# A change to a kernel

A Trainium2 kernel in raw Bass. Each change is traced through the code before it is run; then its result is given, and at the end why.

## The inputs

From the reference program:

~~~python
kernel_name = 'mk_macaron_d1_jaxref_r4_1f1334'
~~~

The reference program's inputs, by name, type and shape:

~~~text
L0_attn_x: float32 [8, 1024, 256]
L0_attn_Wa: float32 [256, 64]
L0_attn_ba: float32 [64]
L0_attn_Wb: float32 [256, 64]
L0_attn_bb: float32 [64]
L0_attn_Wc: float32 [256, 64]
L0_attn_bc: float32 [64]
L0_attn_Wd: float32 [256, 256]
L0_attn_bd: float32 [256]
L0_attn_Wy: float32 [64, 256]
L0_attn_by: float32 [256]
L0_ffn_ln_gamma: float32 [256]
L0_ffn_ln_beta: float32 [256]
L0_ffn_fc1_q: int32 [256, 1024]
L0_ffn_fc1_scales: float32 [2, 1024]
L0_ffn_fc1_bias: float32 [1024]
L0_ffn_fc2_q: int32 [1024, 256]
L0_ffn_fc2_scales: float32 [8, 256]
L0_ffn_fc2_bias: float32 [256]
~~~

## The kernel

This version passes the check below. Parts that the changes do not touch are left out, as marked.

~~~python
from contextlib import ExitStack
import concourse.bass as bass
from concourse import mybir
ALU = mybir.AluOpType
ACT = mybir.ActivationFunctionType
AX = mybir.AxisListType
F32 = mybir.dt.float32
F32R = mybir.dt.float32r
I32 = mybir.dt.int32
P = 128
TILE = 512
SUB = TILE // P
LAG = 4
WIDE = 4096.0
EPS = 1e-5
ZERO_POINT = 128.0
def macaron_kernel(nc, x, wa, ba, wb, bb, wc, bc, wd, bd, wy, by, gamma, beta,
                   q1, s1, b1, q2, s2, b2, out):
    B, S, D = x.shape
    N = wa.shape[1]
    F = q1.shape[1]
    NT = B * S // TILE
    KC = D // P
    FC = F // P
    PAIRS = (NT - 6) // 2
    NATIVE = 2
    SPLIT = FC - NATIVE
    SUMS = SPLIT + 1
    BANKS = (((1, 1, 2, 1, 0, 2, 1, 0), (0, 0, 0, 2, 1, 0, 2, 1)),
             ((2, 2, 1, 2, 0, 1, 2, 0), (0, 0, 0, 1, 2, 0, 1, 2)))
    STATISTICS_AT = (4, 5)
    RESIDUAL_AT = 1
    RSQRT_AT = 2
    NORMALISE_AT = ((6, 7), (5, 6), (5, 6))
    TURN_AT = ((4, 5), (1, 3), (0, 2))
    TURN_OUT_AT = ((((0, 0), 5), ((0, 1), 5), ((1, 0), 6), ((1, 1), 6)),
                   (((0, 0), 2), ((0, 1), 3), ((1, 0), 4), ((1, 1), 4)),
                   (((0, 0), 1), ((0, 1), 2), ((1, 0), 2), ((1, 1), 3)))
    LOWER_PART_AT = ((6, 7), (4, 5), (3, 4))
    WARM_UP = (20, 10)
    TURN_BACK_AT = (5, 6)
    ADD_AT = (5, 6)
    assert KC == 2 and 2 * N == P and S == 2 * TILE and FC == 8 and NT % 2 == 0
    assert s1.shape[0] == KC and s2.shape[0] == FC
    x_view = x.rearrange("b s d -> (b s) d").rearrange("(t a p) d -> p t a d", p=P, a=SUB)
    out_view = out.rearrange("b s d -> (b s) d").rearrange("(t a p) d -> p t a d", p=P, a=SUB)
    R_S1, R_B1 = 0, KC * FC
    R_S2 = R_B1 + FC
    R_B2 = R_S2 + FC * KC
    R_GAMMA = R_B2 + KC
    R_BETA = R_GAMMA + KC
    R_AB = R_BETA + KC
    R_C = R_AB + 1
    ROWS = R_C + 1
    with ExitStack() as ctx:
        def sb(name, shape, dt=F32):
            return ctx.enter_context(nc.sbuf_tensor(name, shape, dt))
        def sem(name):
            return ctx.enter_context(nc.semaphore(name))
# ... lines 60 to 62 left out
        q1_sb = sb("q1_sb", [P, KC, F], F32R)
# ... lines 64 to 66 left out
        w2_full = sb("w2_full", [P, NATIVE, D])
# ... lines 68 to 71 left out
        wc_parts = sb("wc_parts", [P, KC, 2, N], F32R)
        wy_hi = sb("wy_hi", [P, D], F32R)
        wy_lo = sb("wy_lo", [P, D], F32R)
        bias_parts = sb("bias_parts", [P, 2, D], F32R)
        ones = sb("ones", [P, P], F32R)
        rows = sb("rows", [ROWS, P])
        cols = sb("cols", [P, ROWS])
        ident = sb("ident", [P, P])
# ... lines 80 to 100 left out
        s2_wide = z_acc[:, 0, :, :].rearrange("p k n -> p (k n)")[:, 0:NATIVE * D].rearrange(
            "p (g d) -> p g d", g=NATIVE)
# ... lines 103 to 111 left out
        bias_raw = sb("bias_raw", [P, 2, D])
        wy_raw = sb("wy_raw", [P, D])
        wc_raw = sb("wc_raw", [P, KC, N])
        ps_fc1 = ctx.enter_context(nc.psum_tensor("ps_fc1", [P, 2, KC, TILE], F32))
        ps_z = ctx.enter_context(nc.psum_tensor("ps_z", [P, 3, TILE], F32))
        ps_tr = ctx.enter_context(nc.psum_tensor("ps_tr", [P, TILE], F32))
# ... lines 118 to 120 left out
        ps_c = ps_z[:, 1, :]
        ps_mix = ps_fc1
        x_loaded = [sem("x_loaded_even"), sem("x_loaded_odd")]
        x_half_loaded = sem("x_half_loaded")
        rows_zero = sem("rows_zero")
        rows_loaded = sem("rows_loaded")
        mixer_rows_loaded = sem("mixer_rows_loaded")
        q1_loaded = [sem(f"q1_loaded{k}") for k in range(KC)]
        q2_loaded = [sem(f"q2_loaded{k}") for k in range(KC)]
        mixer_loaded = sem("mixer_loaded")
        ident_zero = sem("ident_zero")
        consts_ready = sem("consts_ready")
        rows_turned = sem("rows_turned")
        cols_ready = sem("cols_ready")
        q1_ready = sem("q1_ready")
        q2_ready = sem("q2_ready")
        s2_loaded = sem("s2_loaded")
        w2_int_ready = sem("w2_int_ready")
        w2_ready = sem("w2_ready")
# ... lines 140 to 145 left out
        mixer_rounded = sem("mixer_rounded")
        mixer_ready = sem("mixer_ready")
# ... lines 148 to 153 left out
        xhat_ready = sem("xhat_ready")
# ... lines 155 to 184 left out
        def col(r):
            return cols[:, r:r + 1]
        def wait(eng, signal, count):
            if type(count) is not int or count > 0:
                eng.wait_ge(signal, count)
        def native(g):
            return g < NATIVE
        def added_after(g):
            return max(g - NATIVE + 2, 1)
        def split_count(ff, g):
            return SPLIT * ff + (g - NATIVE)
        def split_slot(g, par):
            return (g - NATIVE + SPLIT * par) % 4
        def slot_free(step, g):
            return 2 * step - (6 if g - 4 >= NATIVE else 2 * (FC - SPLIT) + 6)
        def bank_of(g, n, par):
            return ps_z[:, BANKS[par][n][g], :]
        def filled_before(bank, g, n, ff, par):
            here = [(j, m) for j in range(FC) for m in range(KC)]
            before = here[:here.index((g, n))] if g < FC else here
            for back, uses, p in ((0, before, par), (1, here, 1 - par)):
                for j, m in reversed(uses):
                    if BANKS[p][m][j] == bank:
                        return m, SUMS * (ff - back) + added_after(j)
        def mix_bank(t, par, half):
            if type(t) is int and t == NT - 1:
                return ps_z[:, half, :]
            return ps_mix[:, par, half, :]
        halves = (range(0, SUB // 2), range(SUB // 2, SUB))
        q2_halves = (slice(0, FC // 2), slice(FC // 2, FC))
        def over_tiles(eng, tile):
            tile(0, 0, 0, 3)
            tile(1, 1, 1, 3)
            with eng.Fori(0, PAIRS) as i:
                tile(2 * i + 2, 0, 2, 3)
                tile(2 * i + 3, 1, 2, 3)
            for behind in (3, 2, 1, 0):
                tile(NT - 1 - behind, 1 - behind % 2, 2, behind)
        def each_tile(tile):
            for t in range(NT):
                tile(t, t % 2, min(t, 2), min(NT - 1 - t, 3))
        block = ctx.enter_context(nc.Block())
        @block.sync
        def _(sp):
            sp.dma_start(resid[:, 0, 0:2, :], x_view[:, 0, 0:2, :]).then_inc(x_half_loaded, 16)
            sp.dma_start(resid[:, 0, 2:4, :], x_view[:, 0, 2:4, :]).then_inc(x_loaded[0], 16)
            for k in range(KC):
                sp.dma_start(q1_int[:, k, :], q1[k * P:(k + 1) * P, :]).then_inc(q1_loaded[k], 16)
            q2_view = q2.rearrange("(g p) d -> p g d", p=P)
            for k, part in enumerate(q2_halves):
                sp.dma_start(q2_int[:, part, :], q2_view[:, part, :]).then_inc(q2_loaded[k], 16)
            sp.dma_start(s2_wide, s2[0:NATIVE, :].rearrange("(o g) d -> o g d", o=1).broadcast_to(
                [P, NATIVE, D])).then_inc(s2_loaded, 16)
            sp.dma_start(resid[:, 1, :, :], x_view[:, 1, :, :]).then_inc(x_loaded[1], 16)
            for par in range(2):
                sp.wait_ge(x_loaded[par], 16)
                sp.dma_start(resid[:, 2 + par, :, :], x_view[:, 2 + par, :, :]).then_inc(x_loaded[par], 16)
            for dst, src in ((wab_sb[:, :, 0:N], wa), (wab_sb[:, :, N:2 * N], wb), (wc_raw[:, :, :], wc),
                             (wd_sb[:, :, :], wd)):
                sp.dma_start(dst, src.rearrange("(k p) n -> p k n", p=P)).then_inc(mixer_loaded, 16)
            sp.wait_ge(raw_zero, 1)
            for at in (0, N):
                sp.dma_start(wy_raw[at:at + N, :], wy).then_inc(mixer_loaded, 16)
            for at in (0, 32):
                for i, v in enumerate((by, bd)):
                    bias = v.rearrange("(a b n) -> a b n", a=1, b=1).broadcast_to([1, 2, D])
                    sp.dma_start(bias_raw[at + i:at + i + 1, :, :], bias).then_inc(mixer_loaded, 16)
            with sp.Fori(0, NT // 2 - 2) as i:
                for par in range(2):
                    sp.wait_ge(x_loaded[par], 16 * i + 32)
                    sp.dma_start(resid[:, 2 * i + (4 + par), :, :],
                                 x_view[:, 2 * i + (4 + par), :, :]).then_inc(x_loaded[par], 16)
            with sp.Fori(0, NT - 1) as t:
                sp.wait_ge(ffn_added, 2 * t + (2 * NT + 2))
                sp.dma_start(out_view[:, t, :, :], resid[:, t, :, :]).then_inc(stored, 16)
            for half in range(2):
                blocks = slice(2 * half, 2 * half + 2)
                sp.wait_ge(ffn_added, 4 * NT - 1 + half)
                sp.dma_start(out_view[:, NT - 1, blocks, :], resid[:, NT - 1, blocks, :]).then_inc(stored, 16)
            sp.wait_ge(stored, 16 * NT + 16)
        @block.gpsimd
        def _(pool):
            nc.gpsimd.memset(rows[:, :], 0.0).then_inc(rows_zero, 1)
            nc.gpsimd.memset(ident[:, :], 0.0).then_inc(ident_zero, 1)
            pool.wait_ge(ident_zero, 1)
            nc.gpsimd.affine_select(out=ident[:, :], in_=ident[:, :], compare_op=ALU.not_equal, fill=1.0,
                                    base=0, pattern=[[-1, P]], channel_multiplier=1).then_inc(consts_ready, 1)
            pool.wait_ge(consts_ready, 1)
            nc.gpsimd.memset(minus_half[:, :, :], -0.5).then_inc(consts_ready, 1)
            pool.wait_ge(consts_ready, 2)
            nc.gpsimd.memset(bias_raw[:, :, :], 0.0).then_inc(raw_zero, 1)
            for v, r, at in ((ba, R_AB, 0), (bb, R_AB, N), (bc, R_C, N)):
                pool.dma_start(rows[r:r + 1, at:at + N],
                               v.rearrange("(a n) -> a n", a=1)).then_inc(mixer_rows_loaded, 16)
            def rsqrt(ln, twice):
                pool.wait_ge(aggr_done, ln + 1)
                wait(pool, xhat_ready, ln)
                n = 2 if twice else 1
                if twice:
                    nc.gpsimd.tensor_scalar(var_terms[:, 0, :], mean_var[:, :, 1], 1.0 + EPS, EPS * EPS,
                                            ALU.mult, ALU.add)
                    nc.gpsimd.tensor_scalar(var_terms[:, 1, :], mean_var[:, :, 1], 4.0, 4.0 * EPS,
                                            ALU.mult, ALU.add)
                else:
                    nc.gpsimd.tensor_scalar(var_terms[:, 0, :], mean_var[:, :, 1], 1.0, EPS, ALU.mult, ALU.add)
                nc.gpsimd.tensor_scalar(neg_mean[:, :], mean_var[:, :, 0], -1.0, 0.0, ALU.mult,
                                        ALU.add).then_inc(terms_ready, 1)
                pool.wait_ge(terms_ready, ln + 1)
                nc.gpsimd.tensor_tensor(rstd[:, 0:n, :], var_terms[:, 0:n, :], minus_half[:, 0:n, :],
                                        ALU.pow).then_inc(rstd_ready, 1)
                pool.wait_ge(rstd_ready, ln + 1)
                if twice:
                    nc.gpsimd.tensor_scalar(res_scale[:, :], rstd[:, 1, :], 1.0, 1.0, ALU.mult, ALU.add)
                means = neg_mean[:, :].rearrange("p (o a) -> p o a", o=1).broadcast_to([P, n, SUB])
                nc.gpsimd.tensor_tensor(shift[:, 0:n, :], rstd[:, 0:n, :], means, ALU.mult).then_inc(shift_ready, 1)
            def normalise(ln, t, blocks=range(SUB)):
                if blocks[0] == 0:
                    pool.wait_ge(shift_ready, ln + 1)
                    wait(pool, turned, 2 * ln)
                for a in blocks:
                    last = nc.gpsimd.tensor_scalar(xhat[:, a, :], resid[:, t, a, :], rstd[:, 0, a:a + 1],
                                                   shift[:, 0, a:a + 1], ALU.mult, ALU.add)
                if blocks[-1] == SUB - 1 or ln == 0:
                    last.then_inc(xhat_ready, 1)
            def residual(ln, t, blocks=range(SUB)):
                if blocks[0] == 0:
                    pool.wait_ge(xhat_ready, ln + 1)
                    if ln == 0:
                        pool.wait_ge(xhat_half_ready, 1)
                for a in blocks:
                    last = nc.gpsimd.tensor_scalar(resid[:, t, a, :], resid[:, t, a, :], res_scale[:, a:a + 1],
                                                   shift[:, 1, a:a + 1], ALU.mult, ALU.add)
                if blocks[-1] == SUB - 1:
                    last.then_inc(resid_scaled, 1)
            def h_low(ln, ff, par, c):
                pool.wait_ge(h_hi_ready, 2 * ff + (c + 1))
                wait(pool, fc1_done, FC * ff - FC)
                nc.gpsimd.tensor_tensor(h_lo[:, par, c, :], h_full[:, c, :], h_hi[:, par, c, :].bitcast(F32),
                                        ALU.subtract).then_inc(h_ready, 1)
            def g_low(ff, g, par):
                if native(g):
                    return
                step, slot = FC * ff + g, split_slot(g, par)
                pool.wait_ge(g_hi_ready, step + 1)
                wait(pool, fc2_done, slot_free(step, g))
                nc.gpsimd.tensor_tensor(g_lo[:, slot, :], g_full[:, g % 2, :], g_hi[:, slot, :].bitcast(F32),
                                        ALU.subtract).then_inc(g_ready, 1)
            def xn_low(t, par, c):
                pool.wait_ge(turned_out, 2 * t + (2 * NT + c + 1))
                nc.gpsimd.tensor_tensor(xn_lo[:, par, c, :], xn[:, par, c, :], xn_hi[:, par, c, :].bitcast(F32),
                                        ALU.subtract).then_inc(xn_ready, 1)
            def cs_low(t, par):
                pool.wait_ge(cs_hi_ready, t + 1)
                if t == NT - 2:
                    pool.wait_ge(resid_scaled, NT + 1)
                elif t == NT - 1:
                    pool.wait_ge(h_ready, 2 * NT + 2)
                else:
                    pool.wait_ge(xn_ready, 2 * t + 4)
                nc.gpsimd.tensor_tensor(cs_parts[N:2 * N, par, :], cs_full, cs_parts[0:N, par, :].bitcast(F32),
                                        ALU.subtract).then_inc(cs_lo_ready, 1)
                pool.wait_ge(cs_lo_ready, t + 1)
            def feed_forward(ff0, ln0):
                def tile(t, par, before, behind):
                    ff, ln = t + ff0, t + ln0
                    lower_at, normalise_at = LOWER_PART_AT[before], NORMALISE_AT[before]
                    for f in range(FC):
                        if f >= 1:
                            g_low(ff, f - 1, par)
                        elif before:
                            g_low(ff - 1, FC - 1, 1 - par)
                        else:
                            rsqrt(ln0 + 1, True)
                            normalise(ln0 + 1, 1)
                        if f in lower_at:
                            if behind >= 1:
                                h_low(ln + 1, ff + 1, 1 - par, lower_at.index(f))
                            elif ff0 == 0:
                                xn_low(0, 0, lower_at.index(f))
                        if behind >= 2 or ff0 == 0:
                            t2, twice = (t + 2, True) if behind >= 2 else (1 - behind, False)
                            if f == RSQRT_AT:
                                rsqrt(ln + 2, twice)
                            if f in normalise_at:
                                normalise(ln + 2, t2, halves[normalise_at.index(f)])
                        if behind >= 1 and f == RESIDUAL_AT:
                            residual(ln + 1, t + 1)
                if ff0 == 0:
                    rsqrt(ln0, True)
                    normalise(ln0, 0, halves[0])
                    residual(ln0, 0)
                    for c in range(KC):
                        h_low(ln0, ff0, 0, c)
                    pool.wait_ge(s2_loaded, 16)
                    pool.wait_ge(w2_int_ready, 1)
                    nc.gpsimd.tensor_tensor(w2_full[:, :, :], w2_full[:, :, :], s2_wide,
                                            ALU.mult).then_inc(w2_ready, 1)
                each_tile(tile)
                g_low(ff0 + NT - 1, FC - 1, 1)
            feed_forward(0, 0)
            def mixer_tile(t, par, before, behind):
                if before:
                    cs_low(t - 1, 1 - par)
# ... lines 388 to 400 left out
        def _(act):
# ... lines 402 to 404 left out
                     (s2.rearrange("g (n p) -> (g n) p", p=P), R_S2, FC * KC),
                     (b2.rearrange("(n p) -> n p", p=P), R_B2, KC),
                     (gamma.rearrange("(k p) -> k p", p=P), R_GAMMA, KC),
                     (beta.rearrange("(k p) -> k p", p=P), R_BETA, KC)]
            for src, r, n in small:
                act.dma_start(rows[r:r + n, :], src).then_inc(rows_loaded, 16)
            act.wait_ge(consts_ready, 2)
            nc.scalar.activation(silu_table[:, :], minus_half[:, 0, 0:1], ACT.Silu)
            act.wait_ge(rows_turned, 1)
            nc.scalar.activation(cols[:, :], ps_tr2[:, 0:ROWS], ACT.Copy).then_inc(cols_ready, 1)
            for k in range(KC):
                act.wait_ge(q1_loaded[k], 16)
                nc.scalar.activation(q1_sb[:, k, :], q1_int[:, k, :], ACT.Copy,
                                     bias=-ZERO_POINT).then_inc(q1_ready, 1)
            act.wait_ge(cols_ready, 1)
            def affine(ln, ff, par, c, outs=(0, 1), bank=ps_tr):
                if 0 in outs:
                    act.wait_ge(turned, 2 * ln + (c + 1))
                    wait(act, h_ready, 2 * ff + (c - 1))
                    nc.scalar.activation(h_full[:, c, :], bank[:, :], ACT.Identity, bias=col(R_BETA + c),
                                         scale=col(R_GAMMA + c)).then_inc(turned_out, 1)
                if 1 in outs:
                    act.wait_ge(turned_out, 2 * ln + (c + 1))
                    wait(act, fc1_done, FC * ff - FC)
                    nc.scalar.activation(h_hi[:, par, c, :], h_full[:, c, :], ACT.Copy).then_inc(h_hi_ready, 1)
            def normalise(ln, t, blocks, signal):
                act.wait_ge(shift_ready, ln + 1)
                wait(act, turned, 2 * ln)
                for a in blocks:
                    last = nc.scalar.activation(xhat[:, a, :], resid[:, t, a, :], ACT.Identity,
                                                bias=shift[:, 0, a:a + 1], scale=rstd[:, 0, a:a + 1])
                last.then_inc(signal, 1)
            def first_group(step, f):
                act.wait_ge(fc1_done, step + 1)
                wait(act, y_ready, step - 1)
                nc.scalar.activation(u_sb[:, f % 2, :], ps_fc1[:, f % 2, 0, :], ACT.Identity,
                                     bias=col(R_B1 + f), scale=col(R_S1 + f)).then_inc(u_ready, 1)
            def first_sum(ff, par):
                for n in range(KC):
                    act.wait_ge(fc2_done, 2 * (FC * ff + (NATIVE - 1)) + (n + 1))
                    wait(act, back_done, 2 * ff - 2)
                    nc.scalar.activation(z_acc[:, par, n, :], bank_of(NATIVE - 1, n, par), ACT.Identity,
                                         bias=col(R_B2 + n)).then_inc(z_added[n], 1)
# ... lines 448 to 459 left out
            def turn_out(t, par, c, outs=(0, 1), bank=ps_tr):
                if 0 in outs:
                    act.wait_ge(turned, 2 * t + (2 * NT + c + 1))
                    nc.scalar.activation(xn[:, par, c, :], bank[:, :], ACT.Copy)
                if 1 in outs:
                    if type(t) is int and t < 2:
                        act.wait_ge(fc1_done, FC * (NT - 1 + t))
                    nc.scalar.activation(xn_hi[:, par, c, :], bank[:, :], ACT.Copy).then_inc(turned_out, 1)
            def feed_forward(ff0, ln0):
                def tile(t, par, before, behind):
                    ff, ln = t + ff0, t + ln0
                    for f in range(FC):
                        first_group(FC * ff + f, f)
                        if f >= 1:
                            silu(ff, f - 1, par)
                        elif before:
                            silu(ff - 1, FC - 1, 1 - par)
                        for (c, rounded), at in TURN_OUT_AT[before]:
                            if at != f:
                                continue
                            if behind:
                                affine(ln + 1, ff + 1, 1 - par, c, (rounded,))
                            elif ff0 == 0:
                                turn_out(0, 0, c, (rounded,))
                        if f - LAG == NATIVE - 1:
                            first_sum(ff, par)
                if ff0 == 0:
                    normalise(ln0, 0, halves[1], xhat_half_ready)
                    for c in range(KC):
                        affine(ln0, ff0, 0, c, bank=(ps_tr, ps_tr2)[c])
                    for k in range(KC):
                        act.wait_ge(q2_loaded[k], 16)
                    nc.scalar.activation(w2_full[:, :, :], q2_int[:, 0:NATIVE, :], ACT.Copy,
                                         bias=-ZERO_POINT).then_inc(w2_int_ready, 1)
                    nc.scalar.activation(q2_sb[:, :, :], q2_int[:, NATIVE:FC, :], ACT.Copy,
                                         bias=-ZERO_POINT).then_inc(q2_ready, 1)
                over_tiles(act, tile)
                silu(ff0 + NT - 1, FC - 1, 1)
            feed_forward(0, 0)
            def mixer_tile(t, par, before, behind):
                act.wait_ge(ab_done, t + 1)
                nc.scalar.activation(a_sb[:, par, :], ps_ab[0:N, :], ACT.Sigmoid,
                                     bias=cols[0:N, R_AB:R_AB + 1]).then_inc(a_ready, 1)
                nc.scalar.activation(b_sb[:, par, :], ps_ab[N:2 * N, :], ACT.Identity,
                                     bias=cols[N:2 * N, R_AB:R_AB + 1]).then_inc(b_ready, 1)
                act.wait_ge(c_done, t + 1)
                nc.scalar.activation(c_part, ps_c[N:2 * N, :], ACT.Identity,
                                     bias=cols[N:2 * N, R_C:R_C + 1]).then_inc(c_part_ready, 1)
                for c in range(KC) if before else ():
                    if behind:
# ... lines 510 to 519 left out
                wait(act, mix_done, 2 * t - 2)
                nc.scalar.activation(cs_parts[0:N, par, :], cs_full, ACT.Copy).then_inc(cs_hi_ready, 1)
            for c in range(KC):
                turn_out(1, 1, c)
# ... lines 524 to 526 left out
        def _(dve):
            def statistics(t, blocks=range(SUB)):
                for a in blocks:
                    last = nc.vector.bn_stats(stats[:, a, :], resid[:, t, a, :])
                if blocks[-1] == SUB - 1:
                    last.then_inc(stats_done, 1)
            def variance(ln):
                dve.wait_ge(stats_done, ln + 1)
                wait(dve, terms_ready, ln)
                nc.vector.memset(wait_holder[:, :], 0.0)
                for a in range(SUB):
                    last = nc.vector.bn_aggr(mean_var[:, a, :], stats[:, a, :])
                last.then_inc(aggr_done, 1)
            def second_group(step, f):
                dve.wait_ge(u_ready, step + 1)
                wait(dve, g_hi_ready, step - 3)
                nc.vector.scalar_tensor_tensor(out=y_sb[:, f % 4, :], in0=ps_fc1[:, f % 2, 1, :],
                                               scalar=col(R_S1 + FC + f), in1=u_sb[:, f % 2, :],
                                               op0=ALU.mult, op1=ALU.add).then_inc(y_ready, 1)
            def add_group(ff, g, par, parts=range(KC)):
                for n in parts if not native(g) else ():
                    dve.wait_ge(fc2_done, 2 * (FC * ff + g) + (n + 1))
                    dve.wait_ge(z_added[n], SUMS * ff + (added_after(g) - 1))
                    z = z_acc[:, par, n, :]
                    nc.vector.scalar_tensor_tensor(out=z, in0=bank_of(g, n, par), scalar=col(R_S2 + KC * g + n),
                                                   in1=z, op0=ALU.mult, op1=ALU.add).then_inc(z_added[n], 1)
            def add_ffn(ff, t, half, bank=back_banks[0]):
                dve.wait_ge(back_done, 2 * ff + (half + 1))
                dve.wait_ge(resid_scaled, ff + 1)
                part = resid[:, t, 2 * half:2 * half + 2, :]
                nc.vector.scalar_tensor_tensor(out=part, in0=bank.rearrange("p (a d) -> p a d", a=2),
                                               scalar=0.25, in1=part, op0=ALU.mult,
                                               op1=ALU.add).then_inc(ffn_added, 1)
            def feed_forward(ff0, ln0):
                def tile(t, par, before, behind):
                    ff, ln = t + ff0, t + ln0
                    for f in range(FC):
                        here = f >= LAG
                        group = (ff if here else ff - 1, (f - LAG) % FC, par if here else 1 - par)
                        if before or here:
                            add_group(*group, range(1))
                        second_group(FC * ff + f, f)
                        if before or here:
                            add_group(*group, range(1, KC))
                        if ff0 and not before and f == 1:
                            for half in range(2):
                                add_mixer(NT - 1, 1, half)
                        if ff0 == 0 and f == STATISTICS_AT[0]:
                            prepare_mixer(behind)
                        if not before and f == 3:
                            if ff0 == 0:
                                dve.wait_ge(x_loaded[0], 32)
                            statistics(2)
                            variance(ln0 + 2)
                        if (behind >= 3 or ff0 == 0) and f in STATISTICS_AT:
                            if behind >= 3 and ff0 == 0 and f == STATISTICS_AT[0]:
                                dve.wait_ge(x_loaded[1 - par], 8 * t + (32 if par == 0 else 40))
                            if not before and f == STATISTICS_AT[0]:
                                dve.wait_ge(aggr_done, ln0 + 3)
                            statistics(t + 3 if behind >= 3 else 2 - behind, halves[STATISTICS_AT.index(f)])
                            if f == STATISTICS_AT[1]:
                                variance(ln + 3)
                        if before and f in ADD_AT:
                            add_ffn(ff - 1, t - 1, ADD_AT.index(f))
                if ff0 == 0:
                    dve.wait_ge(consts_ready, 1)
                    nc.vector.tensor_scalar(ones[:, :], ident[:, :], 0.0, 1.0, ALU.mult, ALU.add)
                    dve.wait_ge(x_half_loaded, 16)
                    statistics(0, halves[0])
                    dve.wait_ge(x_loaded[0], 16)
                    statistics(0, halves[1])
                    variance(ln0)
                    for k in range(KC):
                        largest_of(k, q1_int[:, k, :], q1_loaded[k])
                    for k, part in enumerate(q2_halves):
                        largest_of(KC + k, q2_int[:, part, :].rearrange("p g d -> p (g d)"), q2_loaded[k])
                    find_width()
                    dve.wait_ge(x_loaded[1], 16)
                    statistics(1)
                    variance(ln0 + 1)
                over_tiles(dve, tile)
                end = ff0 + NT
                for f in range(LAG):
                    add_group(end - 1, FC + f - LAG, 1)
                for half in range(2):
                    add_ffn(end - 1, NT - 1, half, back_banks[half if ff0 else 0])
            def prepare_mixer(behind):
                if behind == 3:
                    return
                if behind == 2:
                    dve.wait_ge(mixer_loaded, 16 * 10)
                    nc.vector.tensor_copy(wc_parts[:, :, 0, :], wc_raw[:, :, :])
                    nc.vector.tensor_copy(wy_hi[:, :], wy_raw[:, :])
                    nc.vector.tensor_copy(bias_parts[:, :, :], bias_raw[:, :, :]).then_inc(mixer_rounded, 1)
                    return
                dve.wait_ge(mixer_rounded, 1)
                if behind == 1:
                    nc.vector.tensor_tensor(wc_parts[:, :, 1, :], wc_raw[:, :, :],
                                            wc_parts[:, :, 0, :].bitcast(F32), ALU.subtract)
                    nc.vector.tensor_tensor(wy_lo[:, :], wy_raw[:, :], wy_hi[:, :].bitcast(F32), ALU.subtract)
                    return
                nc.vector.tensor_tensor(bias_parts[32:34, :, :], bias_raw[32:34, :, :],
                                        bias_parts[32:34, :, :].bitcast(F32),
                                        ALU.subtract).then_inc(mixer_ready, 1)
            def add_mixer(t, par, half):
                dve.wait_ge(mix_done, 2 * t + (half + 1))
                part = resid[:, t, 2 * half:2 * half + 2, :]
                nc.vector.tensor_tensor(part, mix_bank(t, par, half).rearrange("p (a d) -> p a d", a=2), part,
                                        ALU.add).then_inc(mix_added, 1)
            def largest_of(i, q, loaded):
                dve.wait_ge(loaded, 16)
                nc.vector.tensor_reduce(out=largest[:, i:i + 1], in_=q, axis=AX.X, op=ALU.max,
                                        apply_absolute_value=True).then_inc(largest_found, 1)
            def find_width():
                dve.wait_ge(largest_found, 4)
# ... lines 642 to 651 left out
                with dve.If(wide > 0):
                    dve.wait_ge(q1_ready, KC)
                    dve.wait_ge(q2_ready, 1)
                    dve.wait_ge(w2_int_ready, 1)
                    chunks = [(q1_low[:, k, :], q1_sb[:, k, :], q1_int[:, k, :]) for k in range(KC)]
                    chunks += [(q2_low[:, :, :], q2_sb[:, :, :], q2_int[:, NATIVE:FC, :])]
                    for i, (low, high, whole) in enumerate(chunks):
# ... lines 659 to 661 left out
                        nc.vector.tensor_tensor(low, whole.bitcast(F32), high.bitcast(F32),
                                                ALU.subtract).then_inc(wide_ready, 1)
            feed_forward(0, 0)
            def scan(t, par):
                dve.wait_ge(b_ready, t + 1)
                nc.vector.scalar_tensor_tensor(out=drive[:, par, :], in0=a_sb[:, par, :], scalar=1.0,
                                               in1=b_sb[:, par, :], op0=ALU.subtract,
                                               op1=ALU.mult).then_inc(drive_ready, 1)
                dve.wait_ge(drive_ready, t + 1)
                nc.vector.tensor_tensor_scan(state[:, par, :], a_sb[:, par, :], drive[:, par, :],
                                             state[:, 0, TILE - 1:TILE] if par else 0.0,
                                             ALU.mult, ALU.subtract).then_inc(state_ready, 1)
            def mixer_tile(t, par, before, behind):
                twice = behind < 2
# ... lines 676 to 681 left out
                dve.wait_ge(c_part_ready, t + 1)
                nc.vector.tensor_tensor(c_sum, ps_c[0:N, :], c_part, ALU.add).then_inc(c_sum_ready, 1)
                if not before:
                    scan(t, par)
# ... lines 686 to 690 left out
                wait(dve, cs_lo_ready, t)
                nc.vector.tensor_tensor(cs_full, c_sb[:, par, :], state[:, par, :], ALU.mult).then_inc(cs_ready, 1)
            over_tiles(dve, mixer_tile)
            feed_forward(NT, 2 * NT)
        @block.tensor
        def _(pe):
            pe.wait_ge(consts_ready, 1)
            pe.wait_ge(rows_loaded, 16 * 6)
            pe.wait_ge(mixer_rows_loaded, 16 * 3)
            nc.tensor.transpose(ps_tr2[:, 0:ROWS], rows[:, :], ident[0:ROWS, 0:ROWS]).then_inc(rows_turned, 1)
            def turn(ln, c, bank=ps_tr, banks=1):
                pe.wait_ge(xhat_ready, ln + 1)
                wait(pe, turned_out, 2 * ln + (c - banks + 1))
                for a in range(SUB):
                    last = nc.tensor.transpose(bank[:, a * P:(a + 1) * P], xhat[:, a, c * P:(c + 1) * P],
                                               ident[:, :])
                last.then_inc(turned, 1)
            def products(out, pairs, start=True, stop=True):
                for i, (w, v) in enumerate(pairs):
                    last = nc.tensor.matmul(out, w, v, start=start and i == 0, stop=stop and i == len(pairs) - 1)
                return last
            def fc1(step, ff, f, par):
                if f == 0:
                    pe.wait_ge(h_ready, 2 * ff + 2)
                wait(pe, y_ready, step - 1)
                for k in range(KC):
                    last = products(ps_fc1[:, f % 2, k, :],
                                    [(w[:, k, f * P:(f + 1) * P], h[:, par, k, :])
                                     for w in q1_parts for h in (h_hi, h_lo)])
                last.then_inc(fc1_done, 1)
            def fc2(ff, g, par):
                if native(g):
                    if type(ff) is int and ff == 0 and g == 0:
                        pe.wait_ge(w2_ready, 1)
                    pe.wait_ge(g_hi_ready, FC * ff + (g + 1))
                else:
                    pe.wait_ge(g_ready, split_count(ff, g) + 1)
                for n in range(KC):
                    if g == 0 or not native(g):
                        chunk, count = filled_before(BANKS[par][n][g], g, n, ff, par)
                        wait(pe, z_added[chunk], count)
                    at = slice(n * P, (n + 1) * P)
                    if native(g):
                        last = nc.tensor.matmul(bank_of(g, n, par), w2_full[:, g, at], g_native[:, g, :],
                                                start=g == 0, stop=g == NATIVE - 1)
                    else:
                        last = products(bank_of(g, n, par), [(w[:, g - NATIVE, at], v[:, split_slot(g, par), :])
                                                             for w in q2_parts for v in (g_hi, g_lo)])
                    last.then_inc(fc2_done, 1)
            def turn_back(ff, par, half, turns, bank=back_banks[0]):
                for n in range(KC):
                    pe.wait_ge(z_added[n], SUMS * ff + SUMS)
                pe.wait_ge(turned_out, turns)
                wait(pe, ffn_added, 2 * ff + (half if bank is back_banks[0] else 0))
                for a in range(2):
                    at = (2 * half + a) * P
# ... lines 747 to 750 left out
            def feed_forward(ff0, ln0):
                def tile(t, par, before, behind):
                    ff, ln = t + ff0, t + ln0
                    for f in range(FC):
                        fc1(FC * ff + f, ff, f, par)
                        if ff0 and not before and f == LAG:
                            pe.wait_ge(mix_added, 2 * NT)
                        if f >= LAG:
                            fc2(ff, f - LAG, par)
                        elif before:
                            fc2(ff - 1, FC + f - LAG, 1 - par)
                        if (behind or ff0 == 0) and f in TURN_AT[before]:
                            if f == TURN_AT[before][0]:
                                wait(pe, ffn_added, 2 * ff - 2)
                            turn(ln + 1, TURN_AT[before].index(f))
                        if ff0 and not before and f == 1:
                            y_products(NT - 1, 1)
                        if before and f in TURN_BACK_AT:
                            turn_back(ff - 1, 1 - par, TURN_BACK_AT.index(f),
                                      2 * ln + (4 if behind or ff0 == 0 else 2))
                over_tiles(pe, tile)
                end = ff0 + NT
                for f in range(LAG):
                    fc2(end - 1, FC + f - LAG, 1)
                    if ff0 == 0 and f < 2:
                        if f == 0:
                            pe.wait_ge(mixer_ready, 1)
                            pe.wait_ge(turned_out, 2 * NT + 2)
                            pe.wait_ge(y_ready, FC * NT - 1)
                        d_products(0, 0, f)
                        if f == 0:
                            pe.wait_ge(ffn_added, 2 * NT - 2)
                        turn(NT + 1, f)
                if ff0:
                    for half in range(2):
                        turn_back(end - 1, 1, half, 6 * NT, back_banks[half])
            def d_products(t, par, half):
                nc.tensor.matmul(mix_bank(t, par, half), ones[:, :],
                                 bias_parts[:, :, :].rearrange("p b d -> p (b d)"), start=True, stop=False,
                                 skip_group_check=True)
                for a in range(2):
                    at = (2 * half + a) * P
                    for k in range(KC):
                        nc.tensor.matmul(mix_bank(t, par, half)[:, a * D:(a + 1) * D], xn[:, par, k, at:at + P],
                                         wd_sb[:, k, :], start=False, stop=False, skip_group_check=True)
            def y_products(t, par):
                pe.wait_ge(cs_lo_ready, t + 1)
                for a in range(SUB):
                    for w in (wy_hi, wy_lo):
                        mm = nc.tensor.matmul(mix_bank(t, par, a // 2)[:, (a % 2) * D:(a % 2 + 1) * D],
                                              cs_parts[:, par, a * P:(a + 1) * P], w[:, :], start=False,
                                              stop=a % 2 == 1 and w is wy_lo, skip_group_check=True)
                    if a % 2:
                        mm.then_inc(mix_done, 1)
            def wait_bank(bank):
                chunk, count = filled_before(bank, FC, 0, NT - 1, 1)
                pe.wait_ge(z_added[chunk], count)
            def mixer_tile(t, par, before, behind):
                pe.wait_ge(turned_out, 2 * t + (2 * NT + 2))
# ... lines 810 to 838 left out
                    y_products(t - 1, 1 - par)
            def program():
                feed_forward(0, 0)
                over_tiles(pe, mixer_tile)
                pe.wait_ge(mix_added, 2 * NT - 2)
                feed_forward(NT, 2 * NT)
            def warm_up(count):
                for _ in range(count):
                    nc.tensor.matmul(ps_fc1[:, 0, 0, 0:P], ident[:, :], ident[:, :], start=True, stop=True)
            warm_up(WARM_UP[0])
            pe.wait_ge(cols_ready, 1)
            pe.wait_ge(xhat_half_ready, 1)
            for c in range(KC):
                turn(0, c, (ps_tr, ps_tr2)[c], 2)
            warm_up(WARM_UP[1])
            pe.wait_ge(largest_found, 5)
            nc.tensor.transpose(ps_z[0:1, 0, 0:P], largest[:, 4:5], ident[:, :]).then_inc(largest_turned, 1)
            pe.wait_ge(flag_ready, 1)
            wide = pe.value_load(wide_flag[0:1, 0:1], min_val=0, max_val=1)
            with pe.If(wide < 1):
                q1_parts, q2_parts = (q1_sb,), (q2_sb,)
# ... lines 860 to 864 left out
_INS = ['L0_attn_x', 'L0_attn_Wa', 'L0_attn_ba', 'L0_attn_Wb', 'L0_attn_bb', 'L0_attn_Wc', 'L0_attn_bc',
# ... lines 866 to 868 left out
def kernel(**inputs):
# ... lines 870 to 875 left out
    for name in _INS:
        a = _np.ascontiguousarray(inputs[name])
        arrays[f"in_{name}"] = a
        args.append(nc.dram_tensor(f"in_{name}", a.shape, _mybir.dt.from_np(a.dtype), kind="ExternalInput").ap())
    shape = inputs['L0_attn_x'].shape
    out = nc.dram_tensor("out_x", shape, _mybir.dt.float32, kind="ExternalOutput").ap()
# ... lines 882 to 885 left out
~~~

## The check

Each version is built for the chip and then run in the instruction-level simulator with its race detector on. The run must end, and the outputs must be finite and agree with the reference within bounds. A version can fail by a data race, a semaphore race, a deadlock, NaN or inf, wrong values, a read of memory that it has not written, or a refusal by the build. The simulator fills memory that was never written with NaN and refuses most reads of bytes that still belong to an earlier tile. The race detector takes semaphore waits and drains, with what follows from them, as order. Queue order serves between TensorE's matmuls and transposes, except in the row-tile case below; on another engine it does not order a compute instruction's write after an earlier compute instruction's read, whatever the distance. It also counts as data races, when nothing orders them, two engines on one PSUM bank and 32-partition quadrant, reads included; two matmuls from different row tiles of one tiling mode into one bank and quadrant; and two Pool instructions in which different Q7 cores both read or both write the same 16 partitions, the cores being counted from each operand's start partition. A wait on an engine's compute instruction covers its earlier compute instructions. Most reads of SBUF or PSUM bytes last written under another tensor's name are refused, padding included.

## Change 1, to the kernel above

~~~diff
--- before.py
+++ after.py
@@ -30,14 +30,14 @@
              ((2, 2, 1, 2, 0, 1, 2, 0), (0, 0, 0, 1, 2, 0, 1, 2)))
     STATISTICS_AT = (4, 5)
     RESIDUAL_AT = 1
-    RSQRT_AT = 2
-    NORMALISE_AT = ((6, 7), (5, 6), (5, 6))
-    TURN_AT = ((4, 5), (1, 3), (0, 2))
+    RSQRT_AT = (5, 3, 2)
+    NORMALISE_AT = ((6, 7), (6, 7), (5, 6))
+    TURN_AT = ((4, 5), (2, 4), (0, 2))
     TURN_OUT_AT = ((((0, 0), 5), ((0, 1), 5), ((1, 0), 6), ((1, 1), 6)),
-                   (((0, 0), 2), ((0, 1), 3), ((1, 0), 4), ((1, 1), 4)),
+                   (((0, 0), 3), ((0, 1), 4), ((1, 0), 5), ((1, 1), 5)),
                    (((0, 0), 1), ((0, 1), 2), ((1, 0), 2), ((1, 1), 3)))
-    LOWER_PART_AT = ((6, 7), (4, 5), (3, 4))
-    WARM_UP = (20, 10)
+    LOWER_PART_AT = ((4, 4), (5, 6), (3, 4))
+    WARM_UP = 14
     TURN_BACK_AT = (5, 6)
     ADD_AT = (5, 6)
     assert KC == 2 and 2 * N == P and S == 2 * TILE and FC == 8 and NT % 2 == 0
@@ -124,7 +124,6 @@
         x_half_loaded = sem("x_half_loaded")
         rows_zero = sem("rows_zero")
         rows_loaded = sem("rows_loaded")
-        mixer_rows_loaded = sem("mixer_rows_loaded")
         q1_loaded = [sem(f"q1_loaded{k}") for k in range(KC)]
         q2_loaded = [sem(f"q2_loaded{k}") for k in range(KC)]
         mixer_loaded = sem("mixer_loaded")
@@ -273,9 +272,6 @@
             nc.gpsimd.memset(minus_half[:, :, :], -0.5).then_inc(consts_ready, 1)
             pool.wait_ge(consts_ready, 2)
             nc.gpsimd.memset(bias_raw[:, :, :], 0.0).then_inc(raw_zero, 1)
-            for v, r, at in ((ba, R_AB, 0), (bb, R_AB, N), (bc, R_C, N)):
-                pool.dma_start(rows[r:r + 1, at:at + N],
-                               v.rearrange("(a n) -> a n", a=1)).then_inc(mixer_rows_loaded, 16)
             def rsqrt(ln, twice):
                 pool.wait_ge(aggr_done, ln + 1)
                 wait(pool, xhat_ready, ln)
@@ -329,6 +325,17 @@
                 wait(pool, fc2_done, slot_free(step, g))
                 nc.gpsimd.tensor_tensor(g_lo[:, slot, :], g_full[:, g % 2, :], g_hi[:, slot, :].bitcast(F32),
                                         ALU.subtract).then_inc(g_ready, 1)
+            def prepare_mixer(behind):
+                pool.wait_ge(mixer_rounded, 1)
+                if behind:
+                    nc.gpsimd.tensor_tensor(wc_parts[:, :, 1, :], wc_raw[:, :, :],
+                                            wc_parts[:, :, 0, :].bitcast(F32), ALU.subtract).then_inc(mixer_ready, 1)
+                    nc.gpsimd.tensor_tensor(wy_lo[:, :], wy_raw[:, :], wy_hi[:, :].bitcast(F32),
+                                            ALU.subtract).then_inc(mixer_ready, 1)
+                else:
+                    nc.gpsimd.tensor_tensor(bias_parts[32:34, :, :], bias_raw[32:34, :, :],
+                                            bias_parts[32:34, :, :].bitcast(F32),
+                                            ALU.subtract).then_inc(mixer_ready, 1)
             def xn_low(t, par, c):
                 pool.wait_ge(turned_out, 2 * t + (2 * NT + c + 1))
                 nc.gpsimd.tensor_tensor(xn_lo[:, par, c, :], xn[:, par, c, :], xn_hi[:, par, c, :].bitcast(F32),
@@ -355,30 +362,27 @@
                             g_low(ff - 1, FC - 1, 1 - par)
                         else:
                             rsqrt(ln0 + 1, True)
-                            normalise(ln0 + 1, 1)
-                        if f in lower_at:
-                            if behind >= 1:
-                                h_low(ln + 1, ff + 1, 1 - par, lower_at.index(f))
-                            elif ff0 == 0:
-                                xn_low(0, 0, lower_at.index(f))
+                        for c in range(KC):
+                            if f == lower_at[c] and behind >= 1:
+                                h_low(ln + 1, ff + 1, 1 - par, c)
+                            elif f == lower_at[c] and ff0 == 0:
+                                xn_low(0, 0, c)
                         if behind >= 2 or ff0 == 0:
                             t2, twice = (t + 2, True) if behind >= 2 else (1 - behind, False)
-                            if f == RSQRT_AT:
+                            if f == RSQRT_AT[before]:
                                 rsqrt(ln + 2, twice)
                             if f in normalise_at:
                                 normalise(ln + 2, t2, halves[normalise_at.index(f)])
                         if behind >= 1 and f == RESIDUAL_AT:
                             residual(ln + 1, t + 1)
+                        if ff0 == 0 and behind < 2 and f == 7:
+                            prepare_mixer(behind)
                 if ff0 == 0:
                     rsqrt(ln0, True)
                     normalise(ln0, 0, halves[0])
                     residual(ln0, 0)
                     for c in range(KC):
                         h_low(ln0, ff0, 0, c)
-                    pool.wait_ge(s2_loaded, 16)
-                    pool.wait_ge(w2_int_ready, 1)
-                    nc.gpsimd.tensor_tensor(w2_full[:, :, :], w2_full[:, :, :], s2_wide,
-                                            ALU.mult).then_inc(w2_ready, 1)
                 each_tile(tile)
                 g_low(ff0 + NT - 1, FC - 1, 1)
             feed_forward(0, 0)
@@ -408,15 +412,17 @@
                      (beta.rearrange("(k p) -> k p", p=P), R_BETA, KC)]
             for src, r, n in small:
                 act.dma_start(rows[r:r + n, :], src).then_inc(rows_loaded, 16)
+            for v, r, at in ((ba, R_AB, 0), (bb, R_AB, N), (bc, R_C, N)):
+                act.dma_start(rows[r:r + 1, at:at + N], v.rearrange("(a n) -> a n", a=1)).then_inc(rows_loaded, 16)
             act.wait_ge(consts_ready, 2)
             nc.scalar.activation(silu_table[:, :], minus_half[:, 0, 0:1], ACT.Silu)
             act.wait_ge(rows_turned, 1)
             nc.scalar.activation(cols[:, :], ps_tr2[:, 0:ROWS], ACT.Copy).then_inc(cols_ready, 1)
-            for k in range(KC):
+            act.wait_ge(cols_ready, 1)
+            def convert_q1(k):
                 act.wait_ge(q1_loaded[k], 16)
                 nc.scalar.activation(q1_sb[:, k, :], q1_int[:, k, :], ACT.Copy,
                                      bias=-ZERO_POINT).then_inc(q1_ready, 1)
-            act.wait_ge(cols_ready, 1)
             def affine(ln, ff, par, c, outs=(0, 1), bank=ps_tr):
                 if 0 in outs:
                     act.wait_ge(turned, 2 * ln + (c + 1))
@@ -434,6 +440,11 @@
                     last = nc.scalar.activation(xhat[:, a, :], resid[:, t, a, :], ACT.Identity,
                                                 bias=shift[:, 0, a:a + 1], scale=rstd[:, 0, a:a + 1])
                 last.then_inc(signal, 1)
+            def round_mixer():
+                act.wait_ge(mixer_loaded, 16 * 10)
+                nc.scalar.activation(wc_parts[:, :, 0, :], wc_raw[:, :, :], ACT.Copy)
+                nc.scalar.activation(wy_hi[:, :], wy_raw[:, :], ACT.Copy)
+                nc.scalar.activation(bias_parts[:, :, :], bias_raw[:, :, :], ACT.Copy).then_inc(mixer_rounded, 1)
             def first_group(step, f):
                 act.wait_ge(fc1_done, step + 1)
                 wait(act, y_ready, step - 1)
@@ -483,10 +494,16 @@
                                 turn_out(0, 0, c, (rounded,))
                         if f - LAG == NATIVE - 1:
                             first_sum(ff, par)
+                        if not before and f == 1:
+                            normalise(ln0 + 1, 1, range(SUB), xhat_ready)
+                        if ff0 == 0 and behind == 2 and f == 7:
+                            round_mixer()
                 if ff0 == 0:
                     normalise(ln0, 0, halves[1], xhat_half_ready)
+                    convert_q1(0)
                     for c in range(KC):
                         affine(ln0, ff0, 0, c, bank=(ps_tr, ps_tr2)[c])
+                    convert_q1(1)
                     for k in range(KC):
                         act.wait_ge(q2_loaded[k], 16)
                     nc.scalar.activation(w2_full[:, :, :], q2_int[:, 0:NATIVE, :], ACT.Copy,
@@ -571,8 +588,6 @@
                         if ff0 and not before and f == 1:
                             for half in range(2):
                                 add_mixer(NT - 1, 1, half)
-                        if ff0 == 0 and f == STATISTICS_AT[0]:
-                            prepare_mixer(behind)
                         if not before and f == 3:
                             if ff0 == 0:
                                 dve.wait_ge(x_loaded[0], 32)
@@ -604,30 +619,16 @@
                     dve.wait_ge(x_loaded[1], 16)
                     statistics(1)
                     variance(ln0 + 1)
+                    dve.wait_ge(s2_loaded, 16)
+                    dve.wait_ge(w2_int_ready, 1)
+                    nc.vector.tensor_tensor(w2_full[:, :, :], w2_full[:, :, :], s2_wide,
+                                            ALU.mult).then_inc(w2_ready, 1)
                 over_tiles(dve, tile)
                 end = ff0 + NT
                 for f in range(LAG):
                     add_group(end - 1, FC + f - LAG, 1)
                 for half in range(2):
                     add_ffn(end - 1, NT - 1, half, back_banks[half if ff0 else 0])
-            def prepare_mixer(behind):
-                if behind == 3:
-                    return
-                if behind == 2:
-                    dve.wait_ge(mixer_loaded, 16 * 10)
-                    nc.vector.tensor_copy(wc_parts[:, :, 0, :], wc_raw[:, :, :])
-                    nc.vector.tensor_copy(wy_hi[:, :], wy_raw[:, :])
-                    nc.vector.tensor_copy(bias_parts[:, :, :], bias_raw[:, :, :]).then_inc(mixer_rounded, 1)
-                    return
-                dve.wait_ge(mixer_rounded, 1)
-                if behind == 1:
-                    nc.vector.tensor_tensor(wc_parts[:, :, 1, :], wc_raw[:, :, :],
-                                            wc_parts[:, :, 0, :].bitcast(F32), ALU.subtract)
-                    nc.vector.tensor_tensor(wy_lo[:, :], wy_raw[:, :], wy_hi[:, :].bitcast(F32), ALU.subtract)
-                    return
-                nc.vector.tensor_tensor(bias_parts[32:34, :, :], bias_raw[32:34, :, :],
-                                        bias_parts[32:34, :, :].bitcast(F32),
-                                        ALU.subtract).then_inc(mixer_ready, 1)
             def add_mixer(t, par, half):
                 dve.wait_ge(mix_done, 2 * t + (half + 1))
                 part = resid[:, t, 2 * half:2 * half + 2, :]
@@ -694,9 +695,12 @@
             feed_forward(NT, 2 * NT)
         @block.tensor
         def _(pe):
+            def warm_up():
+                for _ in range(WARM_UP):
+                    nc.tensor.matmul(ps_fc1[:, 0, 0, 0:P], ident[:, :], ident[:, :], start=True, stop=True)
             pe.wait_ge(consts_ready, 1)
-            pe.wait_ge(rows_loaded, 16 * 6)
-            pe.wait_ge(mixer_rows_loaded, 16 * 3)
+            warm_up()
+            pe.wait_ge(rows_loaded, 16 * 9)
             nc.tensor.transpose(ps_tr2[:, 0:ROWS], rows[:, :], ident[0:ROWS, 0:ROWS]).then_inc(rows_turned, 1)
             def turn(ln, c, bank=ps_tr, banks=1):
                 pe.wait_ge(xhat_ready, ln + 1)
@@ -774,7 +778,7 @@
                     fc2(end - 1, FC + f - LAG, 1)
                     if ff0 == 0 and f < 2:
                         if f == 0:
-                            pe.wait_ge(mixer_ready, 1)
+                            pe.wait_ge(mixer_ready, 3)
                             pe.wait_ge(turned_out, 2 * NT + 2)
                             pe.wait_ge(y_ready, FC * NT - 1)
                         d_products(0, 0, f)
@@ -842,15 +846,10 @@
                 over_tiles(pe, mixer_tile)
                 pe.wait_ge(mix_added, 2 * NT - 2)
                 feed_forward(NT, 2 * NT)
-            def warm_up(count):
-                for _ in range(count):
-                    nc.tensor.matmul(ps_fc1[:, 0, 0, 0:P], ident[:, :], ident[:, :], start=True, stop=True)
-            warm_up(WARM_UP[0])
             pe.wait_ge(cols_ready, 1)
             pe.wait_ge(xhat_half_ready, 1)
             for c in range(KC):
                 turn(0, c, (ps_tr, ps_tr2)[c], 2)
-            warm_up(WARM_UP[1])
             pe.wait_ge(largest_found, 5)
             nc.tensor.transpose(ps_z[0:1, 0, 0:P], largest[:, 4:5], ident[:, :]).then_inc(largest_turned, 1)
             pe.wait_ge(flag_ready, 1)
~~~

### Trace

1. Hunks in order.
   - Constants: `RSQRT_AT` becomes per-`before`; `NORMALISE_AT[1]`, `TURN_AT[1]`, `TURN_OUT_AT[1]` and `LOWER_PART_AT[0:2]` move; `WARM_UP` is 14.
   - `mixer_rows_loaded` is gone. Pool loses three DMAs into `rows`; ACT issues them on `rows_loaded`.
   - Pool gains `prepare_mixer` (`wc_parts`, `wy_lo`, `bias_parts[32:34]`, `mixer_ready` three times).
   - Pool `tile`: `normalise(ln0 + 1, 1)` removed, the lower-part loop rewritten, `prepare_mixer` at f 7, `w2_full` product removed.
   - ACT: `convert_q1` split around `affine`, `round_mixer` added, `normalise(ln0 + 1, 1, range(SUB), xhat_ready)` at f 1.
   - DVE: old `prepare_mixer` removed, `w2_full` product added.
   - PE: warm-up moved before the `rows` transpose, waits `rows_loaded, 16 * 9` and `mixer_ready, 3`.

2. Row loads. ACT issues the `small` DMAs (six, by the old wait `16 * 6`) and three more: 9 * 16 = 144, the new wait. The zeroing of `rows` must precede them; any wait on `rows_zero` would be in the lines left out at 402 to 404. The new DMAs follow the `small` ones on the same sequencer, so they share whatever wait is there. The warm-up matmuls read `ident` after `consts_ready` 1, which only `affine_select` can supply. Closed.

3. `w2_full` on DVE. ACT writes it and increments `w2_int_ready`; DVE waits for that and `s2_loaded`, multiplies, increments `w2_ready`. `s2_wide` lies in `z_acc[:, 0]`, whose next writer is `first_sum`. Can that overtake the read? `first_sum` waits `fc2_done`, and `fc2(0, 0)` waits `w2_ready`. Ordered. Can DVE block ACT? ACT reaches `w2_int_ready` through `affine(0)`, which needs `turned` 2, from PE's opening `turn` calls, from `xhat_ready` 1 and `xhat_half_ready` 1. None needs DVE past `variance(0)`. Closed.

4. ACT's `normalise` of tile 1. It waits `shift_ready` ln0+2 (2 in the first pass) and `turned` 2. Pool supplies the first in `rsqrt(ln0 + 1, True)` at f 0. ACT's read of `resid[:, 1]` is ordered after its load through DVE statistics, `aggr_done` and `shift_ready`. Pool's `residual(ln + 1, t + 1)` at f 1 waits `xhat_ready` 2, which needs ACT's increment, so its rewrite of `resid[:, 1]` follows. The next `rsqrt` also waits `xhat_ready` ln0+2, so `rstd` and `shift` are not overwritten early. Pool's increment 1 precedes `shift_ready` 2, which ACT waits for; increment 3 follows `xhat_ready` 2. No semaphore race there.

5. Does `LOWER_PART_AT[0] = (4, 4)` deadlock? Pool at f 4 does `g_low(ff, 3)`, then `h_low` for c = 0 and 1, needing `h_hi_ready` 3 and 4. ACT gives these at f 5 and 6. ACT f 5 needs `fc1_done` 6; its c=0 affine needs `turned` 3 from PE at f 4. PE f 5 runs `fc1(5)`, `fc2(1)`, then `turn(1, 1)` on `turned_out` 3 from ACT f 5. ACT f 6 needs `fc1_done` 7 and `y_ready` 5. DVE reaches `second_group(5)` at f 5 before it blocks in `variance(3)` on `terms_ready` 3, so `y_ready` 6 exists. `silu(5)` is left out; if it guards `g_full[:, 1]`, the prior reader is `g_low(3)`, already issued. Pool then reaches `rsqrt(2)` at f 5 and releases DVE. No cycle in the printed lines.

6. Tile 1 (before 1). PE turns at f 2 and 4; ACT copies out at 3, 4, 5, 5; Pool lowers at 5 and 6. `turn(2, 0)` needs `xhat_ready` 3, from Pool in tile 0 at f 7. `turn(2, 1)` needs `turned_out` 5, from ACT f 3. PE's `turn_back` at f 5 needs `turned_out` 2·1+4 = 6, from ACT f 5, which needs `fc1(5)`, issued before `turn_back`. `rsqrt(3)` at f 3 needs `aggr_done` 4, from tile 0. A middle tile (before 2) has its former numbers. Closed.

7. Mixer preparation, counts and data. `round_mixer` runs once, at behind 2, after 160 on `mixer_loaded` (4 + 2 + 4 DMAs). Its three copies are covered by `mixer_rounded` 1. Pool's behind 1 call increments `mixer_ready` twice and the behind 0 call once: 3, as PE waits. PE therefore sees every part written. The operands are SBUF, legal for Pool.

8. Neighbours of the new Pool instructions. The two at behind 1 cover 128 partitions from 0, like the Pool work around them, so core k keeps its 16. The one at behind 0 differs: `nc.gpsimd.tensor_tensor(bias_parts[32:34, :, :], bias_raw[32:34, :, :], ...)`. Its operands start at partition 32. By the check's count, cores are numbered from each operand's start, so core 0 reads and writes partitions 32 and 33. In an instruction starting at 0, core 2 has partitions 32 to 47. Is it separated from such instructions?
   - Before it: tile NT-1 at f 7 runs `g_low(ff, 6, par)`, a 128-partition `tensor_tensor`. Lower parts are at 3 and 4, `normalise` at 5 and 6, `residual` needs behind ≥ 1, so `g_low(6)` is the immediate neighbour. Between them stands only `pool.wait_ge(mixer_rounded, 1)`, met by ACT in tile NT-3. It does not cover `g_low(6)`; a wait on `g_ready` for it does not occur.
   - After it: `g_low(ff0 + NT - 1, FC - 1, 1)`, waiting `g_hi_ready` 8·NT and `fc2_done` 2·(8·NT-1)-6 = 16·NT-8. The latter is met through group 3 of the last tile. PE waits `mixer_ready` 3 only after `fc2` of group 4, so nothing in the printed waits follows from the bias subtraction. `silu` is left out, but the unprotected side before the instruction stands regardless.

9. Could queue order on Pool close this? The Trainium skill's GPSIMD Engine Reference states that consecutive Pool instructions are not a barrier between Q7 cores: each core starts the next as soon as its own share is done. Core 0 can finish its share of `g_low(6)` and read partition 32 while core 2 still reads partitions 32 to 47. The check counts that as a data race even on different bytes. The kernel's own `cs_low`, with an output at partition N = 64, shows the needed form: it waits `resid_scaled`, `h_ready` or `xn_ready` from Pool's own preceding work, then `cs_lo_ready` after itself. `prepare_mixer` has neither side.

10. Weighing. Semaphore counts, the ACT normalise, the moved `w2_full` product and the shifted schedule close on the printed lines. The unprotected pair `g_low(6)` and the `bias_parts[32:34]` subtraction is present on every schedule at the end of the first feed-forward, with no order between different cores on partitions 32 to 47. The values would probably be right; the race detector is expected to report first.

Verdict before the run: it fails with a data race (chance of passing: 8 in 100).

### Result

The version failed with a data race.

~~~text
RaceCondition: Single-core race (core 0)
READ(q1_sb) without proper synchronization with prior op WRITE(q1_sb) which is Activation instruction #19, but this READ is only synchronized with Activation instructions through #18.
Prior Instruction I-1871 : ACT Activation wait:S[q1_loaded1]>=16 out=[dt.float32r@q1_sb_set+1024:[[2048, 128], [1, 1024]]] in=[dt.int32@q1_int_set+1024:[[2048, 128], [1, 1024]], -128, 1, 0] func=ActivationFunctionType.Copy  update:S[q1_ready]++1
Current Instruction I-5947 :  PE Matmult out=[dt.float32@ps_fc1_set+512:[[2048, 128], [1, 512]]] in=[dt.float32r@h_hi_set+512:[[2048, 128], [1, 512]], dt.float32r@q1_sb_set+1024:[[2048, 128], [1, 128]]] start_tensor_calc=True stop_tensor_calc=False tile_size=(128, 128) tile_position=(0, 0) 
~~~

## Trying a fix

The message sets ACT instruction #19, `convert_q1(1)` writing `q1_sb` from offset 1024, against a PE matmul reading that half; PE knows ACT only through #18. The change moved `convert_q1(1)` behind both `affine` calls. PE's `fc1` waits `h_ready` 2, which Pool gives after `h_hi_ready` 2 from `affine` c = 1, now earlier than the conversion. Formerly both conversions preceded it. No printed wait gives PE `q1_ready`; DVE's lies inside `wide > 0`. PE needs `q1_ready` KC; after `flag_ready` one wait serves both branches and follows the opening turns ACT needs. Steps 8 and 9's separate Pool hazard also stands: `bias_parts[32:34]` needs a wait on `g_low(6)` before it and one on its own completion after.

~~~diff
--- before.py
+++ after.py
@@ -334,7 +334,9 @@
                                             ALU.subtract).then_inc(mixer_ready, 1)
                 else:
+                    pool.wait_ge(g_ready, split_count(NT - 1, FC - 2) + 1)
                     nc.gpsimd.tensor_tensor(bias_parts[32:34, :, :], bias_raw[32:34, :, :],
                                             bias_parts[32:34, :, :].bitcast(F32),
                                             ALU.subtract).then_inc(mixer_ready, 1)
+                    pool.wait_ge(mixer_ready, 3)
             def xn_low(t, par, c):
                 pool.wait_ge(turned_out, 2 * t + (2 * NT + c + 1))
@@ -854,4 +856,5 @@
             nc.tensor.transpose(ps_z[0:1, 0, 0:P], largest[:, 4:5], ident[:, :]).then_inc(largest_turned, 1)
             pe.wait_ge(flag_ready, 1)
+            pe.wait_ge(q1_ready, KC)
             wide = pe.value_load(wide_flag[0:1, 0:1], min_val=0, max_val=1)
             with pe.If(wide < 1):
~~~

`q1_ready` 2 follows both conversions, and all that ACT needs for them, the two opening turns included, precedes the new PE wait, so no cycle forms. On Pool, `g_low(6)` of tile NT-1 brings `g_ready` to 6·(NT-1)+5, the new count; `mixer_ready` 3 then keeps the final `g_low` behind the subtraction. Both Pool waits count instructions already issued. What remains is a race in left-out lines, such as `silu`, under the shifted schedule. Chance of passing: 80 in 100.

The patched version passed the check.

The pass bears out `pe.wait_ge(q1_ready, KC)`: it orders the flagged read after the conversion, so it cures that fault (the patched version was not run on a chip). It gives up starting chunk 0's first product before chunk 1 is converted. The two Pool waits order the subtraction between `g_low` calls and give up overlap there; no run tested them alone. The forecast's doubt about `silu` rests on left-out lines.

## Why change 1 failed

The check's rule decides: a wait on an engine's compute instruction covers its earlier compute instructions, not later ones. Before the change both conversions stood ahead of `affine`, so the `h_ready` wait covered them.

A chip could be harmed: the Trainium skill's overview says engines have their own instruction streams and synchronise only through semaphores, so PE may read weights not yet written (not run).

The trace in hindsight. The outcome was reached by another cause than the one reported. Step 1 listed "`convert_q1` split around `affine`", but no later step asked which wait orders PE's read of `q1_sb`. Step 10 is false in "the race detector is expected to report first", said of the `g_low(6)` and `bias_parts[32:34]` pair: the report named a read in the first tile.

The Pool pair of steps 8 and 9 recounts correctly from the printed waits, but no run isolates it: the first stopped earlier, and the patched version mends both places at once. Steps 5 and 8 touch `silu`, which is left out; step 2 leans on unseen lines for the `rows` zeroing.

To carry over. When a producer instruction is moved later on its engine, find every reader that was covered only by a wait on another instruction of that engine, and check that the wait still reaches the moved write.
